# A change to a kernel

A Trainium2 kernel in Tile. Each change is traced through the code before it is run; then its result is given, and at the end why.

## The inputs

From the reference program:

~~~python
kernel_name = 'mk_adaln_ffn_d1_seqx_r4_c95fc1'
~~~

The reference program's inputs, by name, type and shape:

~~~text
x: float32 [32, 64, 1024]
itok_B_8_3872: int32 [32]
L0_cond_log_dt: float32 [64]
L0_cond_C: float32 [64, 64, 2]
L0_cond_log_A_real: float32 [64, 64]
L0_cond_A_imag: float32 [64, 64]
L0_cond_D: float32 [64]
L0_ffn_gate_qweight: int32 [128, 2752]
L0_ffn_gate_scales: float16 [8, 2752]
L0_ffn_gate_zeros: int32 [8, 344]
L0_ffn_up_qweight: int32 [128, 2752]
L0_ffn_up_scales: float16 [8, 2752]
L0_ffn_up_zeros: int32 [8, 344]
L0_ffn_down_qweight: int32 [344, 1024]
L0_ffn_down_scales: float16 [22, 1024]
L0_ffn_down_zeros: int32 [22, 128]
~~~

## The kernel

This version passes the check below.

~~~python
from contextlib import ExitStack, nullcontext
import numpy as np
import concourse.bass as bass
import concourse.tile as tile
from concourse import mybir
from concourse._compat import with_exitstack
F32 = mybir.dt.float32
F16 = mybir.dt.float16
F8 = mybir.dt.float8e4
I32 = mybir.dt.int32
I8 = mybir.dt.int8
U8 = mybir.dt.uint8
U16 = mybir.dt.uint16
AF = mybir.ActivationFunctionType
ALU = mybir.AluOpType
SIZE = {F32: 4, I32: 4, F16: 2}
PSUM = bass.MemoryType.PSUM
DRAM = bass.MemoryType.DRAM
B, H, L, N = 32, 64, 1024, 64
INTER = 2752
GH, GI = 8, 22
NT = 43
NI = 21
PIECE, ZBYTES = 2048, 66560
DN_CUTS = [(0, 8), (8, 16), (16, 22)]
KSCALE = 64.0
PLACES = {("a", "pair"): 1, ("a", "single"): 2, ("b", "pair"): 3}
MAGIC = 12582912.0
RATES = {"first": (0.5, 4.6), "fill": (1.0, 0.8), "third": 0.5, "convs": 1.9}
HOP, MM, LANDING = 220.0, 215.7, 6000.0
LAG, HEAD_STARTS = 2, [4, 2, 1]
DVE_ROOM, ACT_ROOM = 1200.0, 1500.0
LOG2E = 1.4426950408889634
LN2_HI = 0.693359375
LN2_LO = -2.12194440e-4
TWO_PI = 6.283185307179586
EXPM1 = (0.00139338, 0.00836325, 0.04166646, 0.16666577, 0.5, 1.0)
def split_bits(v, *bits):
    parts = []
    for b in bits:
        e = np.floor(np.log2(abs(v)))
        q = 2.0 ** (e - b + 1)
        p = np.floor(v / q) * q
        parts.append(float(p))
        v -= p
    return parts + [float(np.float32(v))]
C1, C2, C3 = split_bits(TWO_PI, 8, 8)
NCONST = 109
def shape_constants():
    c = np.zeros((128, NCONST), np.float32)
    c[:, 0:32] = np.arange(32)
    c[:, 32:64] = 32 * np.arange(32)
    c[:64, 64], c[64:, 64] = 0.0, -0.25
    c[:64, 65], c[64:, 65] = -0.25, 0.0
    c[:64, 66], c[64:, 66] = 2.0, -2.0
    c[:, 67] = np.array([0, 4] * 64, np.int32).view(np.float32)
    c[:, 76] = 1.0
    c[:, 108] = -64.0
    c[:, 68:76] = np.arange(128)[:, None] + 128 * np.arange(8)[None, :]
    return c
def head_coefficients(nc, side, co, temp, prm, sgn, h0, nh):
    t = lambda n=1: temp([128, n, nh], F32) if n > 1 else temp([128, nh], F32)
    ts, tt, stt = nc.vector.tensor_scalar, nc.vector.tensor_tensor, nc.vector.scalar_tensor_tensor
    gt, gs = side.tensor_tensor, side.tensor_scalar
    hs = slice(h0, h0 + nh)
    wide = lambda a: a.unsqueeze(1).to_broadcast([128, 2, nh])
    def expm1_parts(x):
        n = x.shape[1] if len(x.shape) == 3 else 1
        k, r, q, p2 = t(n), t(n), t(n), t(n)
        ts(k, x, LOG2E, MAGIC, ALU.mult, ALU.add)
        ts(k, k, -MAGIC, None, ALU.add)
        stt(r, k, -LN2_HI, x, ALU.mult, ALU.add)
        stt(r, k, -LN2_LO, r, ALU.mult, ALU.add)
        yield
        ts(p2.bitcast(I32), k, 127.0, 8388608.0, ALU.add, ALU.mult)
        ts(q, r, EXPM1[0], None, ALU.mult)
        for c in EXPM1[1:]:
            stt(q, q, c, r, ALU.add, ALU.mult)
        yield
        return q, p2
    ex = t(2)
    ts(ex, prm[:, 0:2, hs], -87.0, 88.0, ALU.max, ALU.min)
    q, p2 = yield from expm1_parts(ex)
    stt(ex, q, 1.0, p2, ALU.add, ALU.mult)
    ea, dt = ex[:, 0], ex[:, 1]
    aim, c2 = prm[:, 2, hs], prm[:, 3:5, hs]
    na, wh, wl = (co[k][:, hs] for k in ("na", "wh", "wl"))
    w, m = t(), t()
    stt(na, ea, -1.0, dt, ALU.mult, ALU.mult)
    tt(w, aim, dt, ALU.mult)
    yield True
    ts(wh, w, 1.0 / TWO_PI, MAGIC / 8192.0, ALU.mult, ALU.add)
    ts(wh, wh, -MAGIC / 8192.0, None, ALU.add)
    stt(wl, wh, -C1, w, ALU.mult, ALU.add)
    yield
    stt(wl, wh, -C2, wl, ALU.mult, ALU.add)
    stt(wl, wh, -C3, wl, ALU.mult, ALU.add)
    ts(m, wh, MAGIC, -MAGIC, ALU.add, ALU.add)
    tt(wh, wh, m, ALU.subtract)
    ts(wl, wl, 1.0 / TWO_PI, None, ALU.mult)
    yield
    fr, sn, sh = t(), t(), t()
    tt(fr, wh, wl, ALU.add)
    ts(fr, fr, 0.5, -0.5, ALU.min, ALU.max)
    a2, m2, d, p, q2, wri, sd, wa, wb = t(), t(), t(), t(2), t(2), t(2), t(2), t(2), t(2)
    gt(a2, ea, ea, ALU.mult)
    gt(m2, aim, aim, ALU.mult)
    gt(d, a2, m2, ALU.add)
    yield
    gt(p, c2, wide(ea), ALU.mult)
    gt(q2, c2, wide(aim), ALU.mult)
    gt(wri[:, 0], q2[:, 1], p[:, 0], ALU.subtract)
    gt(wri[:, 1], q2[:, 0], p[:, 1], ALU.add)
    yield True
    nc.scalar.activation(sh, fr, AF.Sin, scale=3.1415925)
    nc.scalar.activation(sn, fr, AF.Sin, scale=6.283185)
    nc.vector.reciprocal(d, d)
    gs(sd[:, 0], d, sgn, None, ALU.mult)
    gs(sd[:, 1], d, 2.0, None, ALU.mult)
    yield
    gt(wa, wri, sd, ALU.mult)
    gt(wb[:, 0], wri[:, 1], sd[:, 0], ALU.mult)
    gt(wb[:, 1], wri[:, 0], sd[:, 1], ALU.mult)
    x2 = t()
    ts(x2, na, -87.0, None, ALU.max)
    q, p2 = yield from expm1_parts(x2)
    yield
    em, e = t(), t()
    tt(em, q, p2, ALU.mult)
    stt(e, q, 1.0, p2, ALU.add, ALU.mult)
    stt(em, p2, -1.0, em, ALU.add, ALU.add)
    yield
    cm, n0, n1 = t(), t(), t()
    stt(cm, sh, -2.0, sh, ALU.mult, ALU.mult)
    stt(n0, cm, 1.0, em, ALU.add, ALU.mult)
    tt(n1, e, sn, ALU.mult)
    tt(n0, n0, cm, ALU.add)
    yield
    ab = co["ab"][:, :, hs]
    tt(wa, wa, wide(n0), ALU.mult)
    tt(wb, wb, wide(n1), ALU.mult)
    tt(ab[:, 0], wa[:, 0], wb[:, 0], ALU.add)
    tt(ab[:, 1], wa[:, 1], wb[:, 1], ALU.subtract)
    yield True
def decay_tables(nc, pool, co, cst, h0):
    xd = pool.tile([128, 8, 64], F32, name=f"xd{h0 // 8}", bufs=1, tag=f"xd{h0 // 8 % 4}")
    for h in range(8):
        nc.scalar.activation(xd[:, h, :], cst[:, 0:64], AF.Exp, scale=co["na"][:, h0 + h:h0 + h + 1])
    return xd
def decay_tables_wide(nc, pool, co, cst, h0, nh):
    xd = pool.tile([128, nh, 64], F32, name=f"xw{nh}")
    for h in range(0, nh, 8):
        nc.gpsimd.tensor_tensor(
            xd[:, h:h + 8], co["na"][:, h0 + h:h0 + h + 8].unsqueeze(2).to_broadcast([128, 8, 64]),
            cst[:, 0:64].unsqueeze(1).to_broadcast([128, 8, 64]), ALU.mult)
    yield
    nc.scalar.activation(xd, xd, AF.Exp)
    yield [xd[:, h:h + 8] for h in range(0, nh, 8)]
def phase_tables(nc, side, pool, co, cst, h0, nh):
    ts, tt, stt = nc.vector.tensor_scalar, nc.vector.tensor_tensor, nc.vector.scalar_tensor_tensor
    hs = slice(h0, h0 + nh)
    idx = cst[:, 0:64].unsqueeze(1).to_broadcast([128, nh, 64])
    per = lambda a, n: a[:, hs].unsqueeze(2).to_broadcast([128, nh, n])
    t = lambda name, n: pool.tile([128, nh, n], F32, name=name)
    off1, off2 = cst[:, 64:65], cst[:, 65:66]
    ph, pl = t("ph", 64), t("pl", 64)
    tt(ph, per(co["wh"], 64), idx, ALU.mult)
    yield
    side.tensor_tensor(pl, per(co["wl"], 64), idx, ALU.mult)
    r1, r2 = t("r1", 64), t("r2", 32)
    yield
    ts(r1, ph, off1, MAGIC, ALU.add, ALU.add)
    ts(r2, ph[:, :, 32:], off2, MAGIC, ALU.add, ALU.add)
    yield
    stt(r1, r1, MAGIC, ph, ALU.subtract, ALU.subtract)
    stt(r2, r2, MAGIC, ph[:, :, 32:], ALU.subtract, ALU.subtract)
    yield
    stt(r1, r1, off1, pl, ALU.subtract, ALU.subtract)
    last = stt(r2, r2, off2, pl[:, :, 32:], ALU.subtract, ALU.subtract)
    yield
    for r in (r1, r2):
        nc.scalar.activation(r, r, AF.Sin, scale=3.1415925)
    for r in (r1, r2):
        sq_op = nc.scalar.activation(r, r, AF.Square, scale=1.4142135623730951)
    return r1, r2, sq_op, last
def kernel_factors(nc, pool, co, xd, s1, s2, h0, nh):
    tt, stt = nc.vector.tensor_tensor, nc.vector.scalar_tensor_tensor
    per = lambda a: a[:, h0:h0 + nh].unsqueeze(2).to_broadcast([128, nh, 32])
    t = lambda name: pool.tile([128, 8, 32], F32, name=name, bufs=2)[:, :nh, :]
    e1, e2 = t("e1t"), t("e2t")
    stt(e2, s1[:, :, :32], 1.0, xd[:, :, :32], ALU.subtract, ALU.mult)
    stt(e1, s1[:, :, 32:], 1.0, per(co["ab"][:, 0]), ALU.subtract, ALU.mult)
    yield
    stt(s2, s2, 1.0, per(co["ab"][:, 1]), ALU.subtract, ALU.mult)
    tt(e1, e1, s2, ALU.add)
    last = tt(e1, e1, xd[:, :, 32:], ALU.mult)
    return e1, e2, last
class Later:
    def __init__(self, make, *args):
        self.make, self.args, self.gen = make, args, None
    def __iter__(self):
        return self
    def __next__(self):
        if self.gen is None:
            self.gen = self.make(*self.args)
        return next(self.gen)
class ScratchPool:
    def __init__(self, take):
        self.take = take
    def tile(self, shape, dtype, name, bufs=None):
        return self.take(shape, dtype, name)
def every(gen):
    for _ in gen:
        pass
def section(gen):
    for last in gen:
        if last:
            return
class Core:
    def __init__(self, ctx, tc, io):
        self.tc, self.nc, self.io = tc, tc.nc, io
        pool = lambda name, **k: ctx.enter_context(tc.tile_pool(name=name, **k))
        self.keep = pool("keep", bufs=1)
        self.cv = pool("cv", bufs=2)
        self.fw = pool("fw", bufs=2)
        self.up_stack = ctx.enter_context(ExitStack())
        self.up = self.up_stack.enter_context(tc.tile_pool(name="up", bufs=4, side="right"))
        self.dram = pool("dram", bufs=1, space=DRAM)
        self.ps, self.ps_stack, self.ps_mode = {}, {}, {}
        for place in "ba":
            self.ps_stack[place] = ctx.enter_context(ExitStack())
            self.banks(place, "single" if place == "a" else "pair")
        self.tp = self.td = self.ta = 0.0
        self.forced = True
        self.bank_free = {"a": [], "b": []}
        self.kpad = self.dram.tile([H, 2, 1152], F16, name="kpad")
        self.dm, self.known, self.ready = {}, set(), set()
        self.marks = {}
        self.sg, self.t0, self.us, self.raw = {}, {}, {}, {}
        self.passed, self.loaded, self.fac = {}, {}, {}
        keep = self.keep
        self.w = keep.tile([128, NI, 2, GH, 128], F8, name="w")
        self.wmix = keep.tile([128, GH, 128], F8, name="wmix")
        self.x = [[keep.tile([128, 8, 512], F16, name=f"x{k}{b}") for k in "hl"] for b in range(2)]
        self.ihl = keep.tile([128, 21, 2, 512], F16, name="ihl")
        self.ic = [keep.tile([128, 512], F16, name=f"ic{b}") for b in range(2)]
        self.spill = self.dram.tile([21, 128, 2, 512], F16, name="spill")
        self.zc = self.dram.tile([128, ZBYTES // 128], U8, name="zc")
    def banks(self, place, mode):
        if self.ps_mode.get(place) != mode:
            self.ps_stack[place].close()
            self.ps[place] = self.ps_stack[place].enter_context(self.tc.tile_pool(
                name=f"ps_{place}_{mode}", bufs=PLACES[place, mode], space=PSUM,
                side="left" if place == "a" else "right"))
            self.ps_mode[place] = mode
    def need(self, *keys):
        forced, self.forced = self.forced, True
        while not self.ready.issuperset(keys):
            next(self.unpacking)
        self.forced = forced
    def psum(self, name, place="a"):
        shape = [128, 2 if self.ps_mode[place] == "pair" else 1, 512]
        return self.ps[place].tile(shape, F32, name=name, tag=place)
    def pool_first(self, out, a, b, op):
        with self.tc.high_priority(offset=300):
            self.nc.gpsimd.tensor_tensor(out, a, b, op)
    def dve(self, ns, ready=0.0):
        self.td = max(self.td, ready) + ns
        return self.td
    def act(self, ns, ready=0.0):
        self.ta = max(self.ta, ready) + ns
        return self.ta
    def pe(self, ns, ready=0.0):
        self.tp = max(self.tp, ready) + ns
    def on_dve(self, dve_ns, act_ns):
        ready = self.tp + HOP
        return max(self.td, ready) + dve_ns <= max(self.ta, ready) + act_ns
    def room(self):
        return self.td <= self.tp + DVE_ROOM and self.ta <= self.tp + ACT_ROOM
    def pause(self, ns):
        until = self.tp + ns
        while self.tp < until and not self.forced:
            yield
    def scratch(self, tiles):
        spaces = [[t.rearrange("p g t -> p (g t)") if len(t.shape) == 3 else t.rearrange("p g k t -> p (g k t)"), 0]
                  for t in tiles]
        def take(shape, dt, name=None):
            n = 1
            for d in shape[1:]:
                n *= d
            size = n * SIZE[dt] // 2
            for sp in spaces:
                if sp[1] + size <= sp[0].shape[1]:
                    v = sp[0][:shape[0], sp[1]:sp[1] + size].bitcast(dt)
                    sp[1] += size
                    if len(shape) == 3:
                        v = v.rearrange("p (a b) -> p a b", b=shape[2])
                    elif len(shape) == 4:
                        v = v.rearrange("p (a b c) -> p a b c", b=shape[2], c=shape[3])
                    return v
            raise ValueError(name)
        return take
    def after(self, key):
        return self.tc.issue_after(self.marks[key]) if key in self.marks else nullcontext()
    def mark(self, key, inst):
        self.marks[key] = inst.ins
    def load_params(self, take):
        nc, io = self.nc, self.io
        self.prm = take([128, 5, H], F32)
        nc.sync.dma_start(self.prm, io["prm"])
        self.cst = self.keep.tile([128, NCONST], F32, name="cst")
        nc.sync.dma_start(self.cst, io["cst"])
    def load_small(self):
        nc, io, take = self.nc, self.io, self.take
        self.lens = take([128, B], I32)
        nc.sync.dma_start(self.lens, io["lens"])
        self.sgu = take([128, NT, GH], F16)
        nc.sync.dma_start(self.sgu, io["sgu"])
        self.sdn = take([128, GH, GI], F16)
        nc.sync.dma_start(self.sdn, io["sdn"])
    def zero_points(self, take):
        nc = self.nc
        ts, stt = nc.vector.tensor_scalar, nc.vector.scalar_tensor_tensor
        raw = take([128, ZBYTES // 512], I32)
        nc.sync.dma_start(raw, self.io["zeros"])
        t = take([128, ZBYTES // 512], I32)
        lanes, out = raw.bitcast(U16), t.bitcast(U16)
        ts(out, lanes, 4, 0x0F00, ALU.logical_shift_right, ALU.bitwise_and)
        ts(lanes, lanes, 0x000F, None, ALU.bitwise_and)
        nc.vector.tensor_tensor(out, out, lanes, ALU.bitwise_or)
        ts(out, out, 0x3F3F, None, ALU.bitwise_xor)
        nc.sync.dma_start(self.zc, t.bitcast(U8))
    def masks(self):
        nc = self.nc
        lf = self.take([128, B], F32)
        nc.vector.tensor_copy(lf, self.lens)
        self.mask = self.keep.tile([128, 8, B], F32, name="mask")
        nc.vector.tensor_tensor(
            self.mask,
            self.cst[:, 68:76].unsqueeze(2).to_broadcast([128, 8, B]),
            lf.unsqueeze(1).to_broadcast([128, 8, B]),
            ALU.is_lt,
        )
        nc.vector.tensor_scalar(self.mask, self.mask, 1.0 / KSCALE, None, ALU.mult)
    def scale_ratios(self, s16, nt, g, name, last_factor):
        nc, keep = self.nc, self.keep
        ratio = keep.tile([128, nt, g - 1], F32, name=name + "r")
        last = keep.tile([128, nt], F32, name=name + "l")
        s, z = self.take([128, nt, g], F32), self.take([128, nt, g], F32)
        with self.after("act"):
            nc.scalar.copy(s, s16)
        for t0, t1, p0, p1, f in last_factor:
            nc.scalar.mul(last[p0:p1, t0:t1], s[p0:p1, t0:t1, g - 1], f)
        nc.vector.tensor_scalar(z, s, 0.0, 2.0 ** -60, ALU.is_equal, ALU.mult)
        nc.vector.tensor_tensor(s, s, z, ALU.add)
        for t0 in range(0, nt, 11):
            t1 = min(nt, t0 + 11)
            nc.vector.reciprocal(z[:, t0:t1], s[:, t0:t1])
        nc.vector.tensor_tensor(ratio, s[:, :, : g - 1], z[:, :, 1:], ALU.mult)
        return ratio, last
    def make_kernel(self, pool, h0, nh, place):
        nc = self.nc
        e1, e2 = self.fac[h0]
        q = self.psum("kq", place)[:32, 0, :32 * nh].rearrange("p (h n) -> p h n", n=32)
        nc.tensor.matmul(q, self.cst[0:1, 76:108], self.dm[h0 // 16][:, h0 % 16:h0 % 16 + nh], start=True, stop=False, skip_group_check=True)
        for h in range(nh):
            nc.tensor.matmul(q[:, h, :], e1[:, h, :], e2[:, h, :], start=False, stop=(h == nh - 1),
                             skip_group_check=True)
        kb = pool.tile([32, 2, 8, 32], F16, name="kb", bufs=2)[:, :, :nh, :]
        self.mark("act", nc.scalar.activation(kb[:, 0], q, AF.Copy, scale=KSCALE))
        self.mark(("kb", h0), nc.vector.scalar_tensor_tensor(kb[:, 1], q, KSCALE, kb[:, 0], ALU.mult, ALU.subtract))
        for k in range(2):
            (nc.scalar if h0 < 24 else nc.sync).dma_start(
                self.kpad[h0:h0 + nh, k, 128:].rearrange("h (a b) -> a h b", b=32), kb[:, k])
        self.known.update(range(h0, h0 + nh))
    def taps(self, pool, h0):
        if h0 // 16 not in self.dm:
            dm = pool.tile([1, 16, 32], F32, name="dm") if h0 >= 32 else self.take([1, 16, 32], F32)
            self.nc.sync.dma_start(dm, self.io["dpad"][:, h0:h0 + 16, :])
            self.dm[h0 // 16] = dm
    def tables(self, pool, h0, nh, key=None):
        held = h0 >= 24
        steps = phase_tables(self.nc, self.nc.vector, pool, self.co, self.cst, h0, nh)
        while True:
            try:
                with self.after("dve" if held else key), self.after("act" if held else None):
                    next(steps)
            except StopIteration as done:
                self.tab, sq_op = done.value[:2], done.value[2]
                self.mark(("r", h0), done.value[3])
                break
            self.dve(800)
            yield
        self.mark(("sq", h0), sq_op)
        self.act(5000)
        yield
        yield from self.pause(5000)
    def factors(self, pool, h0, nh, xd):
        steps = kernel_factors(self.nc, pool, self.co, xd, *self.tab, h0, nh)
        while True:
            try:
                with self.after("dve" if h0 >= 24 else None):
                    next(steps)
            except StopIteration as done:
                self.fac[h0] = done.value[:2]
                self.mark(("e", h0), done.value[2])
                break
            self.dve(800)
            yield
        self.dve(800)
        yield
    def decays(self, take, starts):
        steps = decay_tables_wide(self.nc, ScratchPool(take), self.co, self.cst, starts[0], 8 * len(starts))
        next(steps)
        for _ in range(4):
            yield
        with self.after("act"):
            xds = next(steps)
        self.act(2000 * len(xds))
        yield
        yield from self.pause(3000)
        self.xds = dict(zip(starts, xds))
    def conv_fetch(self, k):
        self.raw[k] = [self.take([128, 32 * B], d) for d in (F32, F16, F16)]
        self.us[k] = [r.rearrange("p (c h b) -> p c h b", h=4, b=B) for r in self.raw[k]]
        self.nc.sync.dma_start(self.raw[k][0], self.io["xF"][k])
    def conv_split(self, k, act, dve):
        u, uh, ul = self.us[k]
        with self.after(act):
            self.nc.scalar.copy(uh, u)
        with self.after(dve):
            self.nc.vector.tensor_tensor(ul, u, uh, ALU.subtract)
        self.us[k] = uh, ul
    def conv_load(self, h0):
        nc = self.nc
        u = self.cv.tile([128, 8, 4, B], F32, name="u", bufs=1)
        self.mark("sp", nc.sync.dma_start(u.rearrange("p c h b -> p (c h b)"), self.io["xF"][h0 // 4]))
        uh = self.cv.tile([128, 8, 4, B], F16, name="uh")
        ul = self.cv.tile([128, 8, 4, B], F16, name="ul")
        with self.after("act"):
            nc.scalar.copy(uh, u)
        self.act(1000)
        with self.after("dve"):
            nc.vector.tensor_tensor(ul, u, uh, ALU.subtract)
        self.dve(1200)
        return uh, ul
    def toeplitz(self, h):
        halves = lambda t: t.rearrange("p (k l) -> p k l", k=2)
        if h < 8 or h == 15:
            j = h % 15
            t0 = halves(self.w[:, 5 + 2 * j:7 + 2 * j].rearrange("p i k g w -> p (i k g w)").bitcast(F16))
        elif 11 <= h < 15:
            t0 = halves(self.raw[h - 11][0].bitcast(F16))
        elif 19 <= h < 22:
            t0 = halves(self.raw[h - 18][0].bitcast(F16))
        else:
            t0 = self.cv.tile([128, 2, L], F16, name="t0", bufs=3)
        load = self.nc.sync.dma_start(
            t0, bass.AP(self.kpad.tensor, self.kpad.offset + h * 2304 + 1, ap=[[1, 128], [1152, 2], [1, L]])
        )
        self.mark("sp", load)
        return t0
    def conv_head(self, hh):
        nc = self.nc
        h = hh % 16
        for k in range(hh, hh + 4):
            if k // 4 not in self.us and k < 64 and (k // 16 == hh // 16 or hh >= 32):
                self.us[k // 4] = self.conv_load(4 * (k // 4))
        for k in range(hh, hh + (16 if hh < 16 else 6 if hh < 32 else 3)):
            if k not in self.t0 and (k // 16 == hh // 16 or hh >= 32) and k in self.known:
                self.t0[k] = self.toeplitz(k)
        uh, ul = self.us[hh // 4]
        t0 = self.t0[hh]
        if h % 2 == 0:
            self.cq = self.psum("cq")[:, 0].rearrange("p (c h b) -> p c h b", h=2, b=B)
        q = self.cq
        for d in range(8):
            self.pe(40 * (8 - d))
            for k, (lw, uu) in enumerate(((0, uh), (0, ul), (1, uh))):
                nc.tensor.matmul(
                    q[:, d:, h % 2, :], t0[:, lw, 128 * d:128 * d + 128], uu[:, 0:8 - d, h % 4, :],
                    start=(d == 0 and k == 0 and h % 2 == 0), stop=(d == 7 and k == 2 and h % 2 == 1),
                    skip_group_check=True,
                )
            yield
        if h % 2 == 1:
            ts = slice(32 * (h - 1), 32 * (h + 1))
            y = self.cv.tile([128, 8, 2, B], F32, name="y", bufs=2)
            yv = y.rearrange("p g h b -> p g (h b)")
            xh, xl = self.x[hh // 16 % 2]
            with self.tc.high_priority(offset=100), nullcontext():
                masked = nc.vector.tensor_tensor(y, q, self.mask.unsqueeze(2).to_broadcast([128, 8, 2, B]), ALU.mult)
                self.mark(("y", hh), masked)
                self.mark("dve", masked)
                self.mark("act", nc.scalar.copy(xh[:, :, ts], yv))
                split = nc.vector if h == 15 else nc.gpsimd
                split.tensor_tensor(xl[:, :, ts], yv, xh[:, :, ts], ALU.subtract)
            self.act(570, self.dve(680, self.tp + HOP) + HOP)
    def conv(self, blk):
        for h in range(16):
            yield from self.conv_head(16 * blk + h)
    def unpack(self, dst, src, z0, key, act=False):
        nc = self.nc
        n = dst.shape[1]
        raw = dst.bitcast(U8)
        z = self.up.tile([128, PIECE], U8, name="z")[:, :n]
        with self.after("sp"):
            nc.sync.dma_start(raw, bass.AP(src.tensor, src.offset, ap=[[src.ap[0][0], 64], [0, 2], [1, n]]))
            self.mark("sp", nc.sync.dma_start(z, bass.AP(self.zc.tensor, self.zc.offset + z0, ap=[[0, 128], [1, n]])))
        due = self.tp + LANDING
        yield
        yield from self.pause(due - self.tp)
        with self.after("dve"):
            nc.vector.tensor_scalar(dst.bitcast(U16), dst.bitcast(U16), self.cst[:, 67:68].bitcast(I32), 0x0F0F,
                                    ALU.logical_shift_right, ALU.bitwise_and)
        self.dve(250 + n / 8)
        cuts = list(range(0, n, 1024)) + [n]
        for a, b in zip(cuts, cuts[1:]):
            lanes = dst[:, a:b].bitcast(I32)
            nc.gpsimd.tensor_tensor(lanes, lanes, z[:, a:b].bitcast(I32), ALU.add)
        yield
        yield from self.pause(2800)
        for a, b in zip(cuts, cuts[1:]):
            if act:
                with self.after("act"):
                    nc.scalar.activation(dst[:, a:b], raw[:, a:b], AF.Identity, bias=self.cst[:, 108:109], saturate=False)
            else:
                with self.after("dve"):
                    nc.vector.tensor_scalar(dst[:, a:b], raw[:, a:b], -64.0, None, ALU.add, saturate=False)
                self.dve(250 + (b - a) / 2)
            if b == n:
                self.ready.add(key)
            yield
    def unpack_gu(self, i):
        if i < NI:
            return self.unpack(self.w[:, i].rearrange("p k g w -> p (k g w)"), self.io["qgu"][i], PIECE * i, ("gu", i),
                               act=i < 3)
        return self.unpack(self.wmix.rearrange("p g w -> p (g w)"), self.io["qmix"], PIECE * NI, ("gu", NI))
    def unpack_dn(self, k, part):
        a, b = DN_CUTS[part]
        return self.unpack(self.wd[k][:, a:b].rearrange("p g w -> p (g w)"), self.io[f"qdn{part}"][k],
                           PIECE * NI + 1024 + 256 * (GI * k + a), ("dn", k, part))
    def rescale(self, q, col):
        if self.on_dve(1280, 1090):
            self.mark("dve", self.nc.vector.tensor_scalar(q, q, col, None, ALU.mult))
            return self.dve(1280, self.tp + HOP) + HOP
        self.mark("act", self.nc.scalar.activation(q, q, AF.Copy, scale=col))
        return self.act(1090, self.tp + HOP) + HOP
    def products(self, i, b, v):
        nc = self.nc
        if b == 0:
            hl = self.ihl[:, i]
        else:
            hl = self.fw.tile([128, 2, 512], F16, name="spill", bufs=1)
        nc.scalar.copy(hl[:, 0], v)
        self.act(520, self.td + HOP)
        self.pool_first(hl[:, 1], v, hl[:, 0], ALU.subtract)
        if b == 1:
            nc.gpsimd.dma_start(self.spill[i], hl)
    def rescale_two(self, q, cols):
        if self.on_dve(1240, 1180):
            self.mark("dve", self.nc.vector.tensor_tensor(q, q, cols.to_broadcast([128, 2, 512]), ALU.mult))
            return self.dve(1240, self.tp + HOP) + HOP
        for k in range(2):
            self.mark("act", self.nc.scalar.activation(q[:, k], q[:, k], AF.Copy, scale=cols[:, k]))
        return self.act(1180, self.tp + HOP) + HOP
    def rescale_bank(self, q, col):
        if self.on_dve(680, 620):
            self.mark("dve", self.nc.vector.tensor_scalar(q, q, col, None, ALU.mult))
            return self.dve(680, self.tp + HOP) + HOP
        self.mark("act", self.nc.scalar.activation(q, q, AF.Copy, scale=col))
        return self.act(620, self.tp + HOP) + HOP
    def bank(self, place):
        free = self.bank_free[place]
        return free.pop(0) if free else 0.0
    def gu_one(self, i, b, place):
        nc = self.nc
        self.need(("gu", i))
        q = self.psum("chq", place)
        xh, xl = self.x[b]
        ready = self.bank(place)
        for g in range(GH):
            self.pe(4 * MM, ready)
            for k in range(2):
                lw = self.w[:, i, k, g, :]
                nc.tensor.matmul(q[:, k], lw, xh[:, g, :], start=(g == 0), stop=False, skip_group_check=True)
                nc.tensor.matmul(q[:, k], lw, xl[:, g, :], start=False, stop=(g == GH - 1), skip_group_check=True)
            if g < GH - 1:
                ready = self.rescale_two(q, self.rgu[:, i:i + NI + 1:NI, g:g + 1])
                yield
        sg = self.fw.tile([128, 2, 512], F32, name="sg", tag="sg", bufs=2)[:, 0]
        nc.scalar.activation(sg, q[:, 0], AF.Silu, scale=self.lgu[:, i:i + 1])
        sg_end = self.act(580, self.tp + HOP)
        v = self.fw.tile([128, 2, 512], F32, name="v", bufs=1)[:, 0]
        nc.vector.scalar_tensor_tensor(v, q[:, 1], self.lgu[:, NI + i:NI + i + 1], sg, ALU.mult, ALU.mult)
        self.bank_free[place].append(self.dve(660, sg_end + HOP) + HOP)
        self.products(i, b, v)
        yield
    def gu_pair(self, ct, place):
        nc = self.nc
        self.need(("gu", ct % 21 if ct < 42 else 21))
        q = self.psum("chq", place)
        ready = self.bank(place)
        for g in range(GH):
            self.pe(4 * MM, ready)
            lw = self.wmix[:, g] if ct == 42 else self.w[:, ct % NI, ct // NI, g, :]
            for b, (xh, xl) in enumerate(self.x):
                nc.tensor.matmul(q[:, b], lw, xh[:, g, :], start=(g == 0), stop=False, skip_group_check=True)
                nc.tensor.matmul(q[:, b], lw, xl[:, g, :], start=False, stop=(g == GH - 1), skip_group_check=True)
            if g < GH - 1:
                ready = self.rescale(q, self.rgu[:, ct, g:g + 1])
                yield
        last = self.lgu[:, ct:ct + 1]
        if ct < 21:
            sg = self.fw.tile([128, 2, 512], F32, name="sg", tag="sg", bufs=2)
            nc.scalar.activation(sg, q, AF.Silu, scale=last)
            self.bank_free[place].append(self.act(1130, self.tp + HOP) + HOP)
            self.sg[ct] = sg
        elif ct < 42:
            v = self.fw.tile([128, 2, 512], F32, name="v", bufs=1)
            nc.vector.scalar_tensor_tensor(v, q, last, self.sg.pop(ct - 21), ALU.mult, ALU.mult)
            self.bank_free[place].append(self.dve(1280, self.tp + HOP) + HOP)
            for b in range(2):
                self.products(ct - 21, b, v[:, b])
        else:
            sg = self.fw.tile([128, 2, 512], F32, name="sg", tag="sg", bufs=2)
            v = self.fw.tile([128, 2, 512], F32, name="v", bufs=1)
            lo, hi = slice(0, 64), slice(64, 128)
            nc.scalar.activation(sg[hi], q[lo], AF.Silu, scale=last[lo])
            nc.vector.scalar_tensor_tensor(v[hi], q[hi], last[hi], sg[hi], ALU.mult, ALU.mult)
            self.bank_free[place].append(self.dve(1280, self.act(1130, self.tp + HOP) + HOP) + HOP)
            self.act(1040, self.td + HOP)
            self.dve(1000, self.ta + HOP)
            for b, ic in enumerate(self.ic):
                nc.scalar.copy(ic[hi], v[hi, b])
                nc.vector.tensor_tensor(ic[lo], v[hi, b], ic[hi], ALU.subtract)
        yield
    def dn_pair(self, k, blk, place):
        nc = self.nc
        apart = self.ps_mode[place] == "single"
        if apart:
            qs = [self.psum("chq", place)[:, 0] for _ in range(2)]
        else:
            q = self.psum("chq", place)
            qs = [q[:, j] for j in range(2)]
        ready = [self.bank(place)] * 2
        for g in range(GI):
            while blk % 2 == 1 and g < 21 and not self.loaded.get((blk, min(20, g + LAG))):
                yield
            if g in (0, 8, 16):
                self.need(("dn", k, g // 8))
            for j in range(2):
                self.pe((2 if g < 21 else 1) * MM, ready[j])
                lw = self.wd[k][:, g, 128 * j:128 * j + 128]
                if g < 21:
                    nc.tensor.matmul(qs[j], lw, self.ihl[:, g, 0], start=(g == 0), stop=False, skip_group_check=True)
                    nc.tensor.matmul(qs[j], lw, self.ihl[:, g, 1], start=False, stop=False, skip_group_check=True)
                    if apart:
                        ready[j] = self.rescale_bank(qs[j], self.rdn[:, 2 * k + j, g:g + 1])
                else:
                    nc.tensor.matmul(qs[j], lw, self.ic[blk % 2], start=False, stop=True, skip_group_check=True)
            if g < 21:
                if not apart:
                    ready = [self.rescale_two(q, self.rdn[:, 2 * k:2 * k + 2, g:g + 1])] * 2
                self.passed[blk, g] = self.passed.get((blk, g), 0) + 1
                if blk % 2 == 0 and self.passed[blk, g] == 4:
                    nc.scalar.dma_start(self.ihl[:, g], self.spill[g])
                    self.loaded[blk + 1, g] = True
                yield
        xr = self.res[k] if blk == 3 else self.residual(self.fw, 2 * k, blk)
        take = self.last_o if blk == 3 else lambda shape, dt: self.fw.tile(shape, dt, name="o", bufs=2)
        o = take([128, 2, 512], F16)
        if not apart and self.on_dve(1240, 1380):
            nc.vector.tensor_tensor(o, q, self.ldn[:, 2 * k:2 * k + 2].unsqueeze(2).to_broadcast([128, 2, 512]), ALU.mult)
            free = self.dve(1240, self.tp + HOP)
        else:
            for j in range(2):
                nc.scalar.activation(o[:, j], qs[j], AF.Copy, scale=self.ldn[:, 2 * k + j:2 * k + j + 1])
                free = self.act(690, self.tp + HOP)
        for j in range(2):
            n = 2 * k + j
            (nc.vector if j == 1 else nc.gpsimd).tensor_tensor(xr[:, j], xr[:, j], o[:, j], ALU.add)
            if blk < 3:
                store = nc.gpsimd
            else:
                store = nc.scalar if apart and j == 1 else nc.sync
            store.dma_start(self.io["out"][128 * n:128 * n + 128, 512 * blk:512 * blk + 512], xr[:, j])
        self.dve(1000)
        self.bank_free[place].append(free + HOP)
        yield
    def residual(self, pool, n0, blk):
        rows, cols = slice(128 * n0, 128 * n0 + 256), slice(512 * blk, 512 * blk + 512)
        xr = pool([128, 2, 512], F32) if callable(pool) else pool.tile([128, 2, 512], F32, name="xr", tag="sg", bufs=2)
        self.nc.sync.dma_start(
            xr, self.io["xT"].rearrange("l h b -> l (h b)")[rows, cols].rearrange("(k p) t -> p k t", p=128))
        return xr
def roll(c, items, sides, wide):
    items, active = list(items), []
    used = {"a": 0, "b": 0}
    stage, credit, starts = 0, {}, list(HEAD_STARTS)
    def place(s):
        if used["b"] < PLACES["b", "pair"]:
            return "b"
        if s in wide and used["a"] == 0:
            return "a"
        return None
    def begin():
        nonlocal stage
        where = place(items[0][0]) if items else None
        if where is None:
            return None
        s, make = items.pop(0)
        if s != stage:
            c.forced = True
            for side, _, must in sides.get(stage, ()):
                for _ in side if must else ():
                    pass
            stage, c.forced = s, False
        if where == "a":
            c.banks("a", "single" if s == 7 else "pair")
        used[where] += 1
        active.append([s, make(where), where, 0, 0 if s < 7 or where == "a" else starts.pop(0)])
        return active[-1]
    recent = []
    def round_of():
        if items:
            return list(active)
        resting = recent[-2:] if len(active) > 2 else recent[-1:]
        return [min((a for a in active if a not in resting or len(active) == 1), key=lambda a: a[3] - a[4])]
    while items or active:
        begin()
        for a in round_of():
            recent.append(a)
            a[3] += 1
            try:
                next(a[1])
            except StopIteration:
                active.remove(a)
                used[a[2]] -= 1
                new = begin()
                if new:
                    new[3] += 1
                    next(new[1])
            now = min([o[0] for o in active] + [stage])
            if now not in wide and used["a"] == 0:
                c.banks("a", "single")
            for side, rate, paced in sides.get(now, ()):
                credit[side] = min(credit.get(side, 0.0) + rate, 2.0 if paced is None else 99.0)
                while credit[side] >= 1 and (paced is not None or c.room()):
                    credit[side] -= 1
                    next(side, None)
@with_exitstack
def tile_ssm_ffn(ctx, tc, io):
    nc = tc.nc
    c = Core(ctx, tc, io)
    keep = c.keep
    def drain(gens):
        for u, ahead in zip(gens, gens[2:] + [None, None]):
            for n, _ in enumerate(u):
                if n == 1 and ahead is not None:
                    next(ahead)
                yield
    unpacks = [c.unpack_gu(i) for i in (*range(NI - 1), NI, NI - 1)] + [Later(c.unpack_dn, k, part) for part in range(3) for k in range(4)]
    unpack_it = c.unpacking = drain(unpacks)
    c.take = c.scratch([c.ihl])
    kg_stack = ExitStack()
    kg = kg_stack.enter_context(tc.tile_pool(name="kg", bufs=1))
    take = c.scratch(c.x[1])
    c.load_params(take)
    zero = take([H, 2, 128], F16)
    nc.gpsimd.memset(zero, 0.0)
    warm = take([128, 1], F32)
    nc.vector.memset(warm, 0.0)
    nc.scalar.activation(warm, warm, AF.Exp)
    co = c.co = {k: keep.tile([128, H], F32, name=k) for k in ("wh", "wl", "na")}
    co["ab"] = keep.tile([128, 2, H], F32, name="ab")
    steps = head_coefficients(nc, nc.vector, co, take, c.prm, c.cst[:, 66:67], 0, 32)
    section(steps)
    c.taps(kg, 0)
    c.zero_points(take)
    c.load_small()
    for k in range(2):
        c.conv_fetch(k)
    nc.sync.dma_start(c.kpad[:, :, 0:128], zero)
    next(unpacks[0])
    next(unpacks[1])
    for k in range(2, 4):
        c.conv_fetch(k)
    c.taps(kg, 16)
    xd = [decay_tables(nc, kg, co, c.cst, 0)]
    section(steps)
    section(steps)
    tables = ScratchPool(take)
    def busy(h0, n):
        e1, e2 = (e.rearrange("p h n -> p (h n)") for e in c.fac[h0])
        for _ in range(n):
            nc.tensor.matmul(c.psum("wq", "b")[:, 0, :128], e1, e2, start=True, stop=True)
    for h0, fillers in ((0, 8), (4, 2)):
        every(c.tables(tables, h0, 4, ("e", 0)))
        if h0 == 0:
            with c.after(("sq", 0)):
                xd.append(decay_tables(nc, kg, co, c.cst, 8))
        every(c.factors(kg, h0, 4, xd[0][:, h0:h0 + 4]))
        c.make_kernel(kg, h0, 4, "b")
        for h in range(h0, h0 + 4):
            c.t0[h] = c.toeplitz(h)
        busy(h0, fillers)
    c.conv_split(0, ("sq", 4), ("e", 4))
    every(c.tables(kg, 8, 8, ("r", 4)))
    c.conv_split(1, ("sq", 4), ("r", 8))
    every(c.factors(kg, 8, 8, xd[1]))
    with c.after(("e", 8)):
        c.masks()
    tc.no_sync_barrier()
    def group_24():
        yield from c.tables(kg, 24, 8)
        yield from c.factors(kg, 24, 8, xd[3])
        while c.forced:
            yield
        c.make_kernel(kg, 24, 8, "a")
        yield
        kg_stack.close()
        wdp = ctx.enter_context(tc.tile_pool(name="wdp", bufs=1))
        c.wd = [wdp.tile([128, GI, 256], F8, name=f"wd{k}") for k in range(4)]
        yield
    group_it = group_24()
    def ratios_gu():
        c.rgu, c.lgu = c.scale_ratios(c.sgu, NT, GH, "gu", [
            (0, 21, 0, 128, 1.0), (21, 42, 0, 128, 0.0625), (42, 43, 0, 64, 1.0), (42, 43, 64, 128, 0.0625)])
    def ratios_dn():
        c.rdn, c.ldn = c.scale_ratios(c.sdn, GH, GI, "dn", [(0, 8, 0, 128, 16.0)])
    def kernel_8():
        c.make_kernel(kg, 8, 8, "b")
        for k in (2, 3):
            c.conv_split(k, "act", ("kb", 8))
        with c.after("act"):
            xd.extend(decay_tables(nc, kg, co, c.cst, h0) for h0 in (16, 24))
        steps = c.tables(kg, 16, 8)
        next(steps)
        next(steps)
        with c.after(("kb", 8)):
            every(steps)
        every(c.factors(kg, 16, 8, xd[2]))
    def load_16():
        c.us[4] = c.conv_load(16)
    events = {23: kernel_8, 63: lambda: busy(4, 6), 72: ratios_gu, 87: load_16, 66: lambda: c.make_kernel(kg, 16, 8, "b")}
    for i, _ in enumerate(c.conv(0)):
        if i in events:
            with c.after("dve" if i == 72 else None):
                events[i]()
        if i in (32, 40, 48, 56, 64, 72, 104, 116, 124):
            next(unpack_it)
        if i in (80, 86, 92, 98, 104, 110):
            next(group_it)
    def second():
        with c.after("dve"):
            ratios_dn()
        for h in range(16, 22):
            c.t0[h] = c.toeplitz(h)
        for h in range(16, 32):
            forced, c.forced = c.forced, True
            while h >= 22 and 24 not in c.known:
                next(group_it)
            c.forced = forced
            yield from c.conv_head(h)
    def third():
        tiles = [c.cv.tile([128, 2, L], F16, name="t0", bufs=3) for _ in range(3)]
        small = [c.cv.tile([128, 8, 4, B], F16, name=k) for k in ("uh", "ul", "uh", "ul")]
        take = c.scratch(tiles[:2])
        c.prm = take([128, 5, H], F32)
        nc.sync.dma_start(c.prm, io["prm"])
        for _ in range(4):
            yield
        coefficients = head_coefficients(nc, nc.vector, co, take, c.prm, c.cst[:, 66:67], 32, 32)
        while True:
            with c.after("dve"), c.after("act"):
                if next(coefficients, "end") == "end":
                    break
            c.dve(1000)
            yield
        yield from c.decays(c.scratch(tiles[2:]), (32, 40))
        c.small = ScratchPool(c.scratch(small))
        c.taps(c.small, 32)
        for h0 in (32, 40):
            yield from c.tables(ScratchPool(c.scratch(tiles[:2])), h0, 8)
            yield from c.factors(c.small, h0, 8, c.xds[h0])
    third_it = third()
    def kernel_item(h0):
        def make(where):
            c.forced = True
            while h0 not in c.fac:
                next(third_it)
            c.forced = False
            c.make_kernel(c.small, h0, 8, where)
            yield
            if h0 == 40:
                c.us[8] = c.conv_load(32)
                for h in range(32, 35):
                    c.t0[h] = c.toeplitz(h)
        return make
    def fourth():
        c.forced = True
        every(third_it)
        c.forced = False
        while not c.ready.issuperset(("dn", k, part) for k in range(4) for part in range(3)):
            yield
        c.up_stack.close()
        with tc.tile_pool(name="kg2", bufs=1, side="right") as kg2:
            space = c.x[1]
            yield from c.decays(c.scratch(space[:1]), (48, 56))
            c.taps(kg2, 48)
            for h0 in (48, 56):
                yield from c.tables(ScratchPool(c.scratch(space[1:])), h0, 8)
                yield from c.factors(kg2, h0, 8, c.xds[h0])
                for _ in range(3):
                    yield
                c.make_kernel(kg2, h0, 8, "a")
                yield
    fourth_it = fourth()
    def convs():
        yield from c.conv(2)
        c.forced = True
        c.need(*(("dn", k, part) for k in range(4) for part in range(3)))
        every(fourth_it)
        c.forced = False
        yield from c.conv(3)
    def residuals():
        take = c.scratch(c.x[0])
        c.res = [c.residual(take, n0, 3) for n0 in (0, 2, 4, 6)]
        c.last_o = c.scratch(c.x[1])
        yield
    convs_it = convs()
    second_it = second()
    sides = {
        0: [(unpack_it, RATES["first"][0], None), (group_it, 1.0, None), (second_it, RATES["first"][1], True)],
        1: [(unpack_it, RATES["fill"][0], None), (third_it, RATES["fill"][1], None)],
        2: [(third_it, RATES["third"], None), (unpack_it, RATES["fill"][0], None)],
        3: [(unpack_it, RATES["fill"][0], None), (fourth_it, RATES["fill"][1], None), (convs_it, RATES["convs"], False)],
        4: [(fourth_it, RATES["fill"][1], None), (convs_it, RATES["convs"], True)],
        6: [(residuals(), 1.0, True)],
    }
    def one(s, b):
        return [(s, lambda where, i=i: c.gu_one(i, b, where)) for i in range(4)]
    def pairs(s, i0):
        order = [ct for i in range(i0, 20) for ct in (i, 21 + i)] + [42, 20, 41]
        chains = [(s, lambda where, ct=ct: c.gu_pair(ct, where)) for ct in order]
        if s == 2:
            for at, h0 in ((33, 40), (29, 32)):
                chains.insert(at, (s, kernel_item(h0)))
        return chains
    def down(s, blk):
        return [(s, lambda where, k=k: c.dn_pair(k, blk, where)) for k in range(4)]
    items = one(0, 0) + one(1, 1) + pairs(2, 4) + down(3, 0) + down(4, 1) + pairs(5, 0) + down(6, 2) + down(7, 3)
    c.td, c.ta = min(c.td, c.tp), min(c.ta, c.tp)
    c.forced = False
    roll(c, items, sides, (1, 2, 5, 6, 7))
def layout(x, itok_B_8_3872, L0_cond_log_dt, L0_cond_C, L0_cond_log_A_real, L0_cond_A_imag, L0_cond_D,
           L0_ffn_gate_qweight, L0_ffn_gate_scales, L0_ffn_gate_zeros, L0_ffn_up_qweight, L0_ffn_up_scales,
           L0_ffn_up_zeros, L0_ffn_down_qweight, L0_ffn_down_scales, L0_ffn_down_zeros):
    A = np.asarray
    xt = A(x).transpose(2, 1, 0)
    C = A(L0_cond_C)
    log_dt = np.broadcast_to(A(L0_cond_log_dt)[None, :], (N, H))
    prm = np.stack([A(L0_cond_log_A_real).T, log_dt, A(L0_cond_A_imag).T, C[:, :, 0].T, C[:, :, 1].T], 1)
    dpad = np.zeros((1, H, 32), np.float32)
    dpad[0, :, 0] = A(L0_cond_D)
    gs, us, ds = A(L0_ffn_gate_scales), A(L0_ffn_up_scales), A(L0_ffn_down_scales)
    cols = np.concatenate([gs[:, :2688], us[:, :2688], gs[:, 2688:], us[:, 2688:]], 1)
    def byte_rows(q):
        return np.ascontiguousarray(q).view(np.uint8).reshape(*q.shape, 4).transpose(0, 2, 1).reshape(-1, q.shape[1])
    def zero_bytes(z):
        return np.ascontiguousarray(z).view(np.uint8)
    qgu = np.stack([byte_rows(A(q)) for q in (L0_ffn_gate_qweight, L0_ffn_up_qweight)], 0).reshape(2, GH, 64, INTER)
    qdn = byte_rows(A(L0_ffn_down_qweight))
    qdn = np.concatenate([qdn, qdn[-32:]], 0).reshape(GI, 64, 4, 256)
    zgu = np.stack([zero_bytes(A(z)) for z in (L0_ffn_gate_zeros, L0_ffn_up_zeros)], 0)
    zdn = zero_bytes(A(L0_ffn_down_zeros)).reshape(GI, 4, 128)
    zeros = np.concatenate([
        zgu[:, :, :1344].reshape(2, GH, NI, 64).transpose(2, 0, 1, 3).ravel(),
        zgu[:, :, 1344:].transpose(1, 0, 2).ravel(), zdn.transpose(1, 0, 2).ravel()])
    io = {
        "xT": xt,
        "xF": xt.reshape(8, 128, 16, 4 * B)[:, ::-1].transpose(2, 1, 0, 3).reshape(16, 128, 32 * B),
        "prm": np.concatenate([prm, prm], 0),
        "cst": shape_constants(),
        "dpad": dpad,
        "lens": np.broadcast_to(A(itok_B_8_3872)[None, :], (128, B)),
        "sgu": cols.reshape(GH, NT, 128).transpose(2, 1, 0),
        "sdn": ds.reshape(GI, 8, 128).transpose(2, 1, 0),
        "zeros": np.ascontiguousarray(np.repeat(zeros, 2).reshape(128, ZBYTES // 128)).view(np.int32),
        "qgu": qgu[..., :2688].reshape(2, GH, 64, NI, 128).transpose(3, 2, 0, 1, 4).reshape(NI, 64, PIECE),
        "qmix": qgu[..., 2688:].transpose(2, 1, 0, 3).reshape(64, PIECE // 2),
        **{f"qdn{i}": qdn[a:b].transpose(2, 1, 0, 3).reshape(4, 64, 256 * (b - a)) for i, (a, b) in enumerate(DN_CUTS)},
    }
    return {k: np.ascontiguousarray(v) for k, v in io.items()}
def kernel(**inputs):
    import concourse.bacc as bacc
    from concourse.bass_utils import run_bass_kernel_spmd
    arrays = layout(**inputs)
    nc = bacc.Bacc("TRN2", target_bir_lowering=False, num_devices=1)
    io = {k: nc.dram_tensor(k, v.shape, mybir.dt.from_np(v.dtype), kind="ExternalInput").ap()
          for k, v in arrays.items()}
    io["out"] = nc.dram_tensor("out", (L, H * B), F32, kind="ExternalOutput").ap()
    with tile.TileContext(nc) as tc:
        tile_ssm_ffn(tc, io)
    r = run_bass_kernel_spmd(nc, [arrays], core_ids=[0])
    out = r.results[0]["out"].reshape(L, H, B)
    return np.ascontiguousarray(out.transpose(2, 1, 0))
~~~

## The check

Each version is built for the chip and then run in the instruction-level simulator with its race detector on. The run must end, and the outputs must be finite and agree with the reference within bounds. A version can fail by a data race, a semaphore race, a deadlock, NaN or inf, wrong values, a read of memory that it has not written, or a refusal by the build. The simulator fills memory that was never written with NaN and refuses most reads of bytes that still belong to an earlier tile. Tile gives a tile its slot at its first write; tiles of one tag take their slots in the order in which the code first writes them, while other ready work may be reordered; a deadlock over slots is found when the kernel is built.

## Change 1, to the kernel above

~~~diff
--- before.py
+++ after.py
@@ -368,6 +368,7 @@
                              skip_group_check=True)
         kb = pool.tile([32, 2, 8, 32], F16, name="kb", bufs=2)[:, :, :nh, :]
         self.mark("act", nc.scalar.activation(kb[:, 0], q, AF.Copy, scale=KSCALE))
+        self.marks["kh", h0] = self.marks["act"]
         self.mark(("kb", h0), nc.vector.scalar_tensor_tensor(kb[:, 1], q, KSCALE, kb[:, 0], ALU.mult, ALU.subtract))
         for k in range(2):
             (nc.scalar if h0 < 24 else nc.sync).dma_start(
@@ -787,28 +788,24 @@
     for k in range(2, 4):
         c.conv_fetch(k)
     c.taps(kg, 16)
-    xd = [decay_tables(nc, kg, co, c.cst, 0)]
+    xd = [decay_tables(nc, kg, co, c.cst, h0) for h0 in (0, 8)]
     section(steps)
     section(steps)
     tables = ScratchPool(take)
     def busy(h0, n):
-        e1, e2 = (e.rearrange("p h n -> p (h n)") for e in c.fac[h0])
+        e1, e2 = (e[:, :4].rearrange("p h n -> p (h n)") for e in c.fac[h0])
         for _ in range(n):
             nc.tensor.matmul(c.psum("wq", "b")[:, 0, :128], e1, e2, start=True, stop=True)
-    for h0, fillers in ((0, 8), (4, 2)):
-        every(c.tables(tables, h0, 4, ("e", 0)))
-        if h0 == 0:
-            with c.after(("sq", 0)):
-                xd.append(decay_tables(nc, kg, co, c.cst, 8))
-        every(c.factors(kg, h0, 4, xd[0][:, h0:h0 + 4]))
-        c.make_kernel(kg, h0, 4, "b")
-        for h in range(h0, h0 + 4):
-            c.t0[h] = c.toeplitz(h)
-        busy(h0, fillers)
-    c.conv_split(0, ("sq", 4), ("e", 4))
-    every(c.tables(kg, 8, 8, ("r", 4)))
-    c.conv_split(1, ("sq", 4), ("r", 8))
+    every(c.tables(tables, 0, 8))
+    every(c.factors(kg, 0, 8, xd[0]))
+    c.make_kernel(kg, 0, 8, "b")
+    for h in range(8):
+        c.t0[h] = c.toeplitz(h)
+    busy(0, 8)
+    every(c.tables(kg, 8, 8, ("e", 0)))
+    c.conv_split(0, ("sq", 0), ("r", 8))
     every(c.factors(kg, 8, 8, xd[1]))
+    c.conv_split(1, ("sq", 8), ("e", 8))
     with c.after(("e", 8)):
         c.masks()
     tc.no_sync_barrier()
@@ -832,8 +829,8 @@
     def kernel_8():
         c.make_kernel(kg, 8, 8, "b")
         for k in (2, 3):
-            c.conv_split(k, "act", ("kb", 8))
-        with c.after("act"):
+            c.conv_split(k, ("kh", 8), ("kb", 8))
+        with c.after(("kh", 8)):
             xd.extend(decay_tables(nc, kg, co, c.cst, h0) for h0 in (16, 24))
         steps = c.tables(kg, 16, 8)
         next(steps)
@@ -843,7 +840,7 @@
         every(c.factors(kg, 16, 8, xd[2]))
     def load_16():
         c.us[4] = c.conv_load(16)
-    events = {23: kernel_8, 63: lambda: busy(4, 6), 72: ratios_gu, 87: load_16, 66: lambda: c.make_kernel(kg, 16, 8, "b")}
+    events = {7: kernel_8, 72: ratios_gu, 87: load_16, 62: lambda: c.make_kernel(kg, 16, 8, "b")}
     for i, _ in enumerate(c.conv(0)):
         if i in events:
             with c.after("dve" if i == 72 else None):
~~~

### Trace

1. Hunks in order.
(a) `make_kernel` adds a dictionary entry `("kh", h0)`, a copy of the mark just set. No instruction is added.
(b) The two 4-head passes of the prologue become one 8-head pass. `xd` 0 and 8 are made together, `busy` slices four heads, and `conv_split` 0 and 1 move and get new order keys. Touched: scratch in `c.x[1]`, kg tags `e1t`, `e2t`, `kb`, `ph..r2`, PSUM tag "b", `kpad`.
(c) `kernel_8` uses `("kh", 8)` in place of `"act"`.
(d) `events`: `kernel_8` at 7 instead of 23, `make_kernel(16)` at 62 instead of 66, and `busy(4, 6)` removed.

2. Hunk (a): is `self.marks["act"]` an instruction at that point? `mark` stores `inst.ins`, and the line before is the activation on kb[:, 0]. So `("kh", 8)` names the ScalarE copy of kernel 8, which stays fixed while `"act"` moves on.

3. Hunk (b), scratch space. `take` covers two x[1] tiles of 4096 fp16 units each. Before the tables: prm 5*64*2 = 640, zero 256, warm 2, zero_points 2*260 = 520.
Head temporaries at nh=32, with 64 units per t(): ex 128, first expm1 512, w and m 128, fr/sn/sh 192, a2/m2/d 192, six wide 768, x2 64, second expm1 256, em/e 128, cm/n0/n1 192. That is 2560.
The sum is 3978, which fits the first tile. `tables(tables, 0, 8)` takes ph 8*64*2 = 1024, pl 1024, r1 1024 and r2 512, so 3584 in the second tile, below 4096. The old pair of 4-head calls took 2*1792, the same sum. No `ValueError`.

4. Is every table input written first? `decay_tables` for 0 and 8 reads co["na"][:, 0:16]. `stt(na, ...)` runs inside the first `section(steps)`, for heads 0 to 31. wh and wl are complete before the second `yield True`, and ab before the third; all three sections precede `tables`. `xd[1]` now exists before `factors(kg, 8, 8, xd[1])`, and kernel_8 still extends to `xd[2]`, `xd[3]`. The tags xd0..xd3 are distinct.

5. Shapes at nh=8. s1 is [128,8,64], s2 [128,8,32], xd[0] [128,8,64]. `kernel_factors` writes all eight heads of e1 and e2, in tiles that were always [128,8,32].
kq is 32*8 = 256 fp32 columns, 1024 bytes, inside one bank. The opening matmul covers all 256 columns with `dm[0][:, 0:8]`, sets their bits, and the eight per-head products accumulate; the Trainium skill's page on PSUM describes this first-then-accumulate rule.
In `busy`, an unsliced e1 would give 256 stationary columns; `e[:, :4]` gives 128 by 128 and matches `[:, 0, :128]`. These reads are of written bytes.

6. Slots of e1t (2): heads 0 take slot 0, 8 slot 1, 16 slot 0, 24 slot 1. Could 16 overwrite something still wanted? fac[0] is read by `make_kernel(0)` and `busy(0, 8)`, both issued before conv. The only later reader of the first passes was `busy(4, 6)`, now gone; fac[4] no longer exists and nothing names it. fac[8] is last read by `make_kernel(8)` in event 7, and group 24 begins at i=80. fac[16] is read at i=62, before factors 24 takes slot 1. kb has the order 0, 8, 16, 24 on two slots, each released by its DMAs. Nothing waits on a later instruction.

7. PSUM "b": three pair slots; kq(0) and then eight wq, each written by one matmul with no reader. They take their slots in order, and the release of each depends on earlier accesses only. Does their start flag hurt the cq group open across heads 0 and 1? The clear reaches only the bank written, so cq keeps its bits.

8. Order keys. Are any forward edges made? `tables(kg, 8, 8, ("e", 0))`: e0 was marked in `factors(kg, 0, 8)`. `conv_split(0, ("sq", 0), ("r", 8))`: both set by the two table calls above it. `conv_split(1, ("sq", 8), ("e", 8))` comes after factors 8. The sq marks are ScalarE and carry the copy; r and e are VectorE and carry the subtract. Every edge points backward, so no cycle. The subtract's data need of uh is tracked by Tile.

9. Toeplitz for 0..7 now in one loop. Slots are w[:, 5+2h:7+2h], h=7 giving 19:21, within 21. `known` holds 0..7 first. The reads of kpad come after the kb DMAs and the zero pad in program order, and Tile orders them.

10. Event 7. Head 0 yields at i=0..7, so at i=7 all its matmuls are emitted. kernel_8 puts 8..15 in `known`; then conv_head(1) scans k=1..16 and loads 8..15 at once, where the old code did so at head 3.
Question: does toeplitz(15) destroy a live table? j = 15 % 15 = 0, so it goes to w[:, 5:7], the table of head 0. Its readers are emitted already, so the DMA waits for them. Had the event come before i=7, it would have been wrong.
11..14 go to raw[0..3][0], the fp32 inputs. Splits 0 and 1 precede conv, and splits 2 and 3 are inside kernel_8, so all four inputs have been read in program order; `us[k]` then points only to raw[k][1] and [2]. 8, 9, 10 take three fresh cv t0 slots; 16 to 18 need them only in `second`, after heads 8 to 10. Heads 2..7 read w[:, 9:21], untouched. The SP queue behind 15 waits on head 0.

11. Split use: conv_head(4) reads us[1], conv_head(8) us[2], conv_head(12) us[3]; all are pairs by then. Masks are written before the first `masked`.

12. Unpack writes: nine `next(unpack_it)` calls in conv 0, with three remaining yields per piece, start pieces 2, 3 and 4 only. Piece 5, which reuses w[:, 5], starts after conv 0. Unchanged by the earlier loads.

13. Hunk (c): `("kh", 8)` equals the old `"act"` at that line for k=2, since make_kernel had just set it. The xd copies follow an earlier ScalarE instruction. `steps` still runs two stages and then after `("kb", 8)`.

14. Event 62 falls in head 7, d=6. `make_kernel(16)` needs fac[16] from event 7, dm[1] from `taps(kg, 16)` and a free "b" slot. PE reaches d=7 after these products; they do not depend on head 7's result, so no loop. kpad 16..23 is written but no head below 16 loads it, because of `k // 16 == hh // 16`. 72 and 87 keep their events.

15. Host-side clocks (`td`, `ta`) change slightly and are clipped by `min(c.td, c.tp)`; they only select engines and pacing, between paths of equal arithmetic.

16. Nothing failing was found. The riskiest access is the early DMA of table 15 over table 0 in w[:, 5:7]; the eighth yield of head 0 closes it, since event 7 comes after `d` = 7. A small residue lies with scheduling that the printed lines do not show. The forecast is a pass.

Verdict before the run: it passes the check (chance of passing: 88 in 100).

### Result

The version passed the check. It also gave the right result on a Trainium2 chip.

## Why change 1 passed

A near version produced NaN or inf:

~~~text
NonfiniteError: ihl_82 has 640 nonfinite elements, 0.48828125%
~~~

From that version to this one:

~~~diff
--- before.py
+++ after.py
@@ -803,9 +803,7 @@
         c.t0[h] = c.toeplitz(h)
     busy(0, 8)
+    every(c.tables(kg, 8, 8, ("e", 0)))
     c.conv_split(0, ("sq", 0), ("r", 8))
-    every(c.tables(kg, 8, 8, ("r", 0)))
     every(c.factors(kg, 8, 8, xd[1]))
-    c.make_kernel(kg, 8, 8, "b")
-    busy(0, 2)
     c.conv_split(1, ("sq", 8), ("e", 8))
     with c.after(("e", 8)):
@@ -829,5 +827,6 @@
     def ratios_dn():
         c.rdn, c.ldn = c.scale_ratios(c.sdn, GH, GI, "dn", [(0, 8, 0, 128, 16.0)])
-    def tables_16():
+    def kernel_8():
+        c.make_kernel(kg, 8, 8, "b")
         for k in (2, 3):
             c.conv_split(k, ("kh", 8), ("kb", 8))
@@ -842,5 +841,5 @@
     def load_16():
         c.us[4] = c.conv_load(16)
-    events = {7: tables_16, 72: ratios_gu, 87: load_16, 62: lambda: c.make_kernel(kg, 16, 8, "b")}
+    events = {7: kernel_8, 72: ratios_gu, 87: load_16, 62: lambda: c.make_kernel(kg, 16, 8, "b")}
     for i, _ in enumerate(c.conv(0)):
         if i in events:
~~~

The delicate place is `toeplitz`: heads 11..14 write into `self.raw[h - 11][0]`, the fp32 conv inputs, and head 15 writes into `w[:, 5:7]`, head 0's table. `conv_head` starts these loads at the start of a head, for each `k in self.known` within 16 heads. Tile orders accesses as the code emits them, so each old reader must be emitted first.

In this version `make_kernel(kg, 8, 8, "b")` runs in `kernel_8` at event 7. When `conv_head(0)` scans, 8..15 are not yet known. The same event then emits `conv_split` for k = 2 and 3 before `conv_head(1)` scans.

The near version put 8..15 in `known` before conv. Its `conv_head(0)` scanned `range(0, 16)` and loaded 13 and 14 over `raw[2][0]` and `raw[3][0]`; the splits in `tables_16` at event 7 then read fp16 tables as fp32. The message fits: `raw` is cut from `ihl`, and 640 elements at 0.48828125% means 131072, one [128, 1024] `uh`. Which of the two splits tripped is not named. Head 0's table was also replaced by head 15's. The deciding rule comes from the code; the message supports it. In the earlier passing kernel, event 23 kept the same order.

The trace in hindsight. Step 10 decided it: it found both reused places and put splits 2 and 3 ahead of the loads.

One sentence there is false: "Had the event come before i=7, it would have been wrong". The scan runs only at a head's start, so any event at i = 0..6 also falls after head 0's scan and before head 1's; the break comes only when 8..15 are known before `conv_head(0)`, as in the near version. Step 16 leans on the same idea when it credits the eighth yield and ranks the `w[:, 5:7]` load first; the run's message concerns `raw`. The sums in steps 3, 5, 9 and 12 recount correctly. The pass settles the scheduling residue of step 16 for this run.

To carry over. When the production of a table moves earlier and a look-ahead loader is gated by a "known" set, check at each scan that every reader of the buffers the loader overwrites in place, here the views of `raw` and `w`, has already been emitted.
